# A change to a kernel

A Trainium2 kernel in Tile. Each change is traced through the code before it is run; then its result is given, and at the end why.

## The inputs

From the reference program:

~~~python
kernel_name = 'mk_conv_preact_d2_conv_nhwc64_2f6f09'
~~~

The reference program's inputs, by name, type and shape:

~~~text
x: float32 [1, 512, 512, 64]
L0_conv_sequence_mask: int32 [1, 512]
L0_conv_norm_w: float32 [64]
L0_conv_norm_b: float32 [64]
L0_conv_left_w: float32 [64, 64]
L0_conv_left_b: float32 [64]
L0_conv_right_w: float32 [64, 64]
L0_conv_right_b: float32 [64]
L0_conv_lgate_w: float32 [64, 64]
L0_conv_lgate_b: float32 [64]
L0_conv_rgate_w: float32 [64, 64]
L0_conv_rgate_b: float32 [64]
L0_conv_ogate_w: float32 [64, 64]
L0_conv_ogate_b: float32 [64]
L0_conv_onorm_w: float32 [64]
L0_conv_onorm_b: float32 [64]
L0_conv_out_w: float32 [64, 64]
L0_conv_out_b: float32 [64]
L1_conv_w_real: float32 [64, 64, 12, 12]
L1_conv_w_imag: float32 [64, 64, 12, 12]
~~~

## The kernel

This version passes the check below. Parts that the changes do not touch are left out, as marked.

~~~python
from contextlib import ExitStack
import numpy as np
import concourse.bass as bass
import concourse.tile as tile
from concourse import mybir
from concourse._compat import with_exitstack
F32 = mybir.dt.float32
I32 = mybir.dt.int32
AF = mybir.ActivationFunctionType
ALU = mybir.AluOpType
AX = mybir.AxisListType
PSUM = bass.MemoryType.PSUM
DRAM = bass.MemoryType.DRAM
P = 128
N = 512
C = 64
S = 4
# ... lines 18 to 20 left out
U = RB // 2
# ... lines 22 to 24 left out
EPS = 1e-5
JC = 32
NJ = N // JC
K = 2 * P
AHEAD = 15
# ... lines 30 to 32 left out
def conv_preact_kernel(ctx: ExitStack, tc: tile.TileContext, t: dict):
    nc = tc.nc
    x, out = t["x"], t["out"]
    const = ctx.enter_context(tc.tile_pool(name="const", bufs=1))
    dram = ctx.enter_context(tc.tile_pool(name="dram", bufs=1, space=DRAM))
# ... lines 38 to 53 left out
    with tc.tile_pool(name="ix", bufs=1) as xp, tc.tile_pool(
        name="ixp", bufs=1, space=PSUM
    ) as xps, tc.manual_schedule():
# ... lines 57 to 90 left out
        def mark(sb):
            for b in range(4):
                one = slice(sb * P, (sb + 1) * P)
# ... lines 94 to 114 left out
    def load_weights(pool, queue):
# ... lines 116 to 127 left out
        ):
            raw = pool.tile([P, P], F32, name="raw_" + name)
            b = pool.tile([P, 1], F32, name="v_" + name)
            if not split:
                nc.vector.memset(raw, 0.0)
            for r in range(2):
                for k in range(2):
                    if split or r == k:
                        queue.dma_start(raw[r * C : (r + 1) * C, k * C : (k + 1) * C], t[parts[k] + "_w"])
                queue.dma_start(b[r * C : (r + 1) * C, :], t[parts[r] + "_b"].rearrange("(c o) -> c o", o=1))
            loaded.append((name, *norms[norm], raw, b, C if split else P))
        def steps(keep, room):
            made = {}
            def begin(name, nw, nb, raw, b, k):
                scaled = pool.tile([P, P], F32, name="scaled_" + name, tag="scaled")
                nc.vector.tensor_scalar(scaled, raw, nw, None, ALU.mult)
                ps = made[name] = room()
                nc.tensor.matmul(ps[:, :P], center, scaled, start=True, stop=True)
                nc.tensor.matmul(ps[:, P : P + 1], raw[:k], nb[:k], start=True, stop=True)
            def end(name, nw, nb, raw, b, k):
                ps = made.pop(name)
# ... lines 149 to 195 left out
    def group_norm_affine(keep, sets, each, name, with_mean=lambda: None, with_variance=lambda ab: None, rooms=None):
# ... lines 197 to 199 left out
        with tc.tile_pool(name="gn_" + name, bufs=1) as gp, ExitStack() as own:
            if rooms is None:
                gps = own.enter_context(tc.tile_pool(name="gnp_" + name, bufs=1, space=PSUM))
# ... lines 203 to 227 left out
            rs = rsqrt(gp, var_ps, 1.0 / n, EPS, [P, groups])
            if groups == G:
                nc.vector.tensor_mul(mine[:, 0, :], rs, pick)
                nc.vector.tensor_reduce(ab[:, 0:1], mine[:, 0, :], AX.X, ALU.add)
            else:
                nc.vector.tensor_copy(ab[:, 0:1], rs)
            nc.vector.tensor_mul(ab[:, 1:2], ab[:, 2:3], ab[:, 0:1])
        return ab
    def spectral(ab2, mode):
        with tc.tile_pool(name="sw", bufs=1) as sw, tc.tile_pool(name="sps", bufs=1, space=PSUM) as sps, tc.tile_pool(
            name="spq", bufs=2, space=PSUM
        ) as spq:
# ... lines 240 to 276 left out
            of = sw.tile([P, MODES, P], F32, name="of")
# ... lines 278 to 286 left out
            for hb in range(4):
                hs = slice(hb * P, (hb + 1) * P)
                for part in range(2):
                    for nh in range(2):
                        ns = slice(6 * nh, 6 * nh + 6)
                        ps = spq.tile([P, 6, C], F32, name="q_ps")
                        for k, basis in enumerate(((0, 1), (2, 0))[part]):
                            nc.tensor.matmul(
                                ps, hinv[:, basis, hs], oft[:, ns, k, :], start=(k == 0), stop=(k == 1)
# ... lines 296 to 298 left out
                nc.gpsimd.dma_start(inv_d[:, hs, :].rearrange("n p o -> p n o"), qt[:, hb])
    def general(gc):
# ... lines 301 to 307 left out
        with tc.tile_pool(name="wprep", bufs=1) as wp, tc.tile_pool(name="wps", bufs=2, space=PSUM) as wps:
            for step in load_weights(wp, nc.scalar)[1](gc, lambda: wps.tile([P, P + 1], F32, name="made_ps")):
# ... lines 310 to 315 left out
        with tc.tile_pool(name="mprep", bufs=1) as mp:
# ... lines 317 to 335 left out
        with tc.tile_pool(name="st1", bufs=1) as sp:
            stats = sp.tile([P, G, NCH, 6], F32, name="stats1")
            with tc.tile_pool(name="st1x", bufs=3) as xp:
# ... lines 339 to 354 left out
        def layer_norm_sums(ps_pool, sq_pool, var, u, src):
            cps = ps_pool.tile([P, N], F32, name="center_ps", tag="a")
            nc.tensor.matmul(cps, center, src, start=True, stop=True)
            sq = sq_pool.tile([P, N], F32, name="sq")
            nc.scalar.activation(sq, cps, AF.Square)
            for b in range(4):
                nc.tensor.matmul(var[:, u, b, :], sq[:, b * P : (b + 1) * P], avg_h, start=True, stop=True)
        def layer_norm_rstd(pool, var):
# ... lines 363 to 366 left out
            rs = pool.tile([P, U * 4 * 2], F32, name="ln_rs")
            nc.vector.reciprocal(rs, sd)
            rb = pool.tile([P, U * 4 * 2, C], F32, name="ln_rb")
            nc.gpsimd.tensor_copy(rb, rs.unsqueeze(2).to_broadcast([P, U * 4 * 2, C]))
# ... lines 371 to 378 left out
        with tc.tile_pool(name="bx", bufs=3) as xp, tc.tile_pool(name="bg", bufs=3) as gp, tc.tile_pool(
            name="bw", bufs=3
        ) as wk, tc.tile_pool(name="bo", bufs=2) as op, tc.tile_pool(name="bpa", bufs=3, space=PSUM) as pa, tc.tile_pool(
            name="bpv", bufs=1, space=PSUM
        ) as pv, tc.tile_pool(name="bpp", bufs=4, space=PSUM) as pp:
# ... lines 384 to 394 left out
            def proj_out(q, gt, rb):
                og = op.tile([P, U * N], F32, name="o_ogate")
                res = [op.tile([P, U * N], F32, name=f"o_sides{a}") for a in range(2)]
                for u in range(U):
                    xn = wk.tile([P, N], F32, name="xn")
                    layer_norm_scale(pa, xn, unit(gt, u), unit(rb, u))
                    def project(k):
                        pair = []
                        for a in range(2):
                            h = slice(a * C, (a + 1) * C)
                            ps = pp.tile([P, N], F32, name=k + "_ps", tag="p")
                            nc.tensor.matmul(ps, weights[k][h], xn[h], start=True, stop=True)
                            pair.append(ps)
                        return pair
                    sigs = []
                    for gps in project("gates"):
                        sig = wk.tile([P, N], F32, name="sig")
                        nc.scalar.activation(sig, gps, AF.Sigmoid, bias=biases["gates"])
                        sigs.append(sig)
                    for a, sps in enumerate(project("sides")):
# ... lines 415 to 429 left out
        with tc.tile_pool(name="cin", bufs=3) as ip, tc.tile_pool(name="cout", bufs=3) as op, tc.tile_pool(
            name="cps", bufs=6, space=PSUM
        ) as pp:
            for c in range(C):
                lt = ip.tile([P, 4, 2, HALF], F32, name="lt")
                rt = ip.tile([P, 4, 2, HALF], F32, name="rt")
                for side, dst in enumerate((lt, rt)):
# ... lines 437 to 457 left out
        with tc.tile_pool(name="st2", bufs=1) as sp:
            stats = sp.tile([P, G, NB, 6], F32, name="stats2")
            with tc.tile_pool(name="dx", bufs=3) as xp, tc.tile_pool(name="dt", bufs=3) as tp, tc.tile_pool(
                name="dg", bufs=2
            ) as gp, tc.tile_pool(name="dw", bufs=3) as wk, tc.tile_pool(
                name="dpa", bufs=3, space=PSUM
            ) as pa, tc.tile_pool(name="dpv", bufs=1, space=PSUM) as pv, tc.tile_pool(
                name="dpp", bufs=3, space=PSUM
            ) as pp, tc.tile_pool(name="dpf", bufs=1, space=PSUM) as pf:
# ... lines 467 to 479 left out
                        on = wk.tile([P, N], F32, name="on")
# ... lines 481 to 510 left out
        with tc.tile_pool(name="ex", bufs=4) as xp, tc.tile_pool(name="ei", bufs=4) as ip, tc.tile_pool(
            name="eps", bufs=6, space=PSUM
# ... lines 513 to 524 left out
    def compact(fc):
# ... lines 526 to 530 left out
        tiles = x.rearrange("o h (k j) c -> (o h k) (j c)", k=NJ)
# ... lines 532 to 542 left out
        def slots_of(engine, jc, first=0, last=JC):
            regs = []
            for k in range(first, last, 16):
                _, some = nc.values_load_multi_w_load_instructions(
# ... lines 547 to 552 left out
        xc = held.enter_context(tc.tile_pool(name="xc", bufs=1)).tile([P, K + 1, 2, C], F32, name="xc")
# ... lines 554 to 566 left out
        center_x = fc.tile([P, P], F32, name="center_x")
        gate_x = fc.tile([P, P], F32, name="gate_x")
        with tc.tile_pool(name="wt", bufs=1) as cp:
            with tc.tile_pool(name="f1", bufs=1) as sp, tc.tile_pool(name="f1x", bufs=2) as xp, tc.tile_pool(
                name="f1y", bufs=4
            ) as yp, tc.tile_pool(name="f1p", bufs=6, space=PSUM) as pt, tc.manual_schedule():
                loaded, _ = load_weights(cp, nc.sync)
                mkp = ExitStack()
                mk = mkp.enter_context(tc.tile_pool(name="mk", bufs=1, space=PSUM))
                made = mk.tile([P, 4, P], F32, name="made_w")
# ... lines 577 to 579 left out
                def scale_weights(i):
                    name, nw, nb, raw, b, k = loaded[i]
                    scales[i] = cp.tile([P, P], F32, name="scaled_" + name, tag="scaled")
                    nc.scalar.mul(scales[i], raw, nw)
                def center_weights(i):
                    name, nw, nb, raw, b, k = loaded[i]
                    nc.tensor.matmul(made[:, i, :], center, scales.pop(i), start=True, stop=True)
                    nc.tensor.matmul(made_b[:, i : i + 1], raw[:k], nb[:k], start=True, stop=False)
                    nc.tensor.matmul(made_b[:, i : i + 1], ident, b, start=False, stop=True)
                def keep_weights():
                    for i, (name, nw, nb, raw, b, k) in enumerate(loaded):
                        weights[name] = raw if i < 2 else fc.tile([P, P], F32, name="w_" + name)
                        nc.scalar.copy(weights[name], made[:, i, :])
# ... lines 593 to 598 left out
                def turn_wide(i):
                    nc.tensor.matmul(made[:, i, :], scales.pop(i), ident, start=True, stop=True)
                def keep_wide():
                    for i, name in enumerate(("ogate", "out")):
                        rows_of[name] = fc.tile([P, C], F32, name="bias_row_" + name)
                        nc.scalar.copy(rows_of[name], made[:, i, :C])
                    nc.scalar.copy(mask_s, made[:, 2:4, :].rearrange("p b k -> p (b k)"))
# ... lines 606 to 609 left out
                def fetch_tile(jc):
                    xg = xp.tile([P, 2, JC, C], F32, name="xg")
                    xgs[jc] = xg, [xg[:, 0], xg[:, 1]] + [yp.tile([P, JC, C], F32, name="yg") for _ in range(2)]
                    for r, part in enumerate(xgs[jc][1]):
                        gather(part.rearrange("p j c -> p (j c)"), tiles, src_i, r, jc)
                def keep(engine, copy, jc, first, last):
                    for j, slot in enumerate(slots_of(engine, jc, first, last), first):
# ... lines 617 to 653 left out
            def load_sides(c, rows=slice(0, P)):
                for k, (name, src) in enumerate((("left", left_d), ("right", right_d))):
# ... lines 656 to 663 left out
            with tc.tile_pool(name="fn", bufs=3) as np_, tc.tile_pool(name="fw", bufs=2) as wk, tc.tile_pool(
                name="fr", bufs=3
            ) as rp, tc.tile_pool(name="fg", bufs=1) as sp, tc.tile_pool(name="fo", bufs=5) as op, tc.tile_pool(
                name="fpt", bufs=2, space=PSUM
            ) as pt, tc.tile_pool(name="fpp", bufs=1, space=PSUM) as pp, tc.tile_pool(
                name="fpc", bufs=1, space=PSUM
            ) as pc, tc.manual_schedule():
# ... lines 671 to 693 left out
                def centered(q):
                    if q % 2 == 0 or q >= lead:
                        cps = spare("cc_ps")
                    else:
                        cps = spare("rc_ps") if q < 7 else pp.tile([P, N], F32, name=four[(q - 7) // 2])
                    cps = cps.rearrange("p (i c) -> p i c", c=C)
                    for i in range(4):
                        nc.tensor.matmul(
                            cps[:, 2 * i : 2 * i + 2, :], gts(q)[:, i * P : (i + 1) * P], center, start=True, stop=True
                        )
                    sq = wk.tile([P, 8, C], F32, name="sqc")
                    nc.scalar.activation(sq, cps, AF.Square)
                    k, n = divmod(q, QB)
                    if n == 0:
                        totals[k] = rp.tile([P, QB * 8], F32, name="total")
                    return sq, totals[k].rearrange("p (r n i) -> p n i r", r=2, n=QB)[:, n]
# ... lines 710 to 712 left out
                def spread(k):
# ... lines 714 to 720 left out
                    for o in (slice(0, N), slice(N, QB * N)) if k == 0 else (slice(0, QB * N),):
                        for r in range(2):
                            h = slice(r * C, (r + 1) * C)
# ... lines 724 to 730 left out
                def project(q, k):
                    made = [pp.tile([P, N], F32, name=f"{k}_c{r}") for r in range(2)]
                    for r, ps in enumerate(made):
                        h = slice(r * C, (r + 1) * C)
                        nc.tensor.matmul(ps, weights[k][h], xns[q][h], start=True, stop=True)
                    return made
# ... lines 737 to 746 left out
                prepare += [lambda: nc.vector.tensor_scalar(center_x, center, ab1[:, 0:1], None, ALU.mult)]
                prepare += [lambda: nc.vector.tensor_scalar(gate_x, weights["ogate"], ab1[:, 0:1], None, ALU.mult)]
# ... lines 749 to 756 left out
                for q in range(-lead - 1, groups):
# ... lines 758 to 780 left out
                    if live(lead):
                        sq, total = centered(q + lead)
# ... lines 783 to 791 left out
                    if live(lead):
                        nc.vector.tensor_reduce(
                            total, sq.rearrange("p (i r) c -> p i r c", r=2), AX.X, ALU.add
# ... lines 795 to 797 left out
                    if live(0):
                        for side, dst in enumerate((left_d, right_d)):
# ... lines 800 to 803 left out
                        if q >= groups - 4:
                            load_sides(q - groups + 4, slice(0, early_rows))
        with held:
            with tc.tile_pool(name="ti", bufs=5) as ip, tc.tile_pool(name="tt", bufs=3) as tp, tc.tile_pool(
                name="to", bufs=4
            ) as op, tc.tile_pool(name="tpt", bufs=5, space=PSUM) as ps_t, tc.tile_pool(
                name="tpo", bufs=3, space=PSUM
            ) as ps_o, tc.manual_schedule():
                turned_c, sides_c = {}, {}
                def turn_sides(c):
                    for name in ("left", "right"):
                        raw = raws.pop((name, c))
                        tps = turned_c[name, c] = ps_t.tile([P, 2, K], F32, name="side_ps")
                        for kb in range(2):
                            for b in range(2):
                                nc.tensor.transpose(
                                    tps[:, kb, b * P : (b + 1) * P], raw[:, b, kb * P : (kb + 1) * P], ident
# ... lines 821 to 846 left out
                for c in range(4):
                    load_sides(c, slice(early_rows, P))
# ... lines 849 to 857 left out
            SIZE = 8
            LEAD = 13
            RING = 5
            first = K * 2 // 64
            total_g = (first + len(units)) * SIZE
            with tc.manual_schedule(), tc.tile_pool(name="late", bufs=1) as lp:
                sets = chunk_sets(lp, 8)
                col_basis = lp.tile([P, 4, M2], F32, name="col_basis")
                nc.scalar.dma_start(col_basis, t["c_table"][:, :, 2:])
                turn = lp.tile([P, P], F32, name="turn")
                nc.scalar.dma_start(turn, t["c_turn"])
                last_basis = lp.tile([P, 8, M2], F32, name="last_basis")
                nc.scalar.dma_start(last_basis, t["c_last_basis"])
                last_mask = lp.tile([P, M2], F32, name="last_mask")
                nc.scalar.dma_start(last_mask, t["c_last_mask"])
                sums = lp.tile([P, MODES, M2], F32, name="sums")
                nc.vector.memset(sums, 0.0)
                def place(i):
                    return places[:, i * 64 * C : (i + 1) * 64 * C].rearrange("p (n c) -> p n c", c=C)
                wide = places[:, 3 * 64 * C : 3 * 64 * C + C * MODES * MODES].rearrange("p (a b) -> p a b", a=C)
                parts = wide.rearrange("p a b -> p (a b)").rearrange("p (k f) -> p k f", k=2)
                modes_t = places[:, 7 * 64 * C : 7 * 64 * C + M2 * C].rearrange("p (m c) -> p m c", c=C)
                def columns(h, pool):
                    q = P if h < 3 else P - JC
                    by = modes_t.rearrange("p (m k) c -> p m (k c)", k=2)
                    ps = pool.tile([P, 4, P], F32, name="t_ps").rearrange("p i k -> p (i k)")[:, : MODES * M2]
                    ps = ps.rearrange("p (m n) -> p m n", m=MODES)
                    for m in range(MODES):
                        nc.tensor.matmul(ps[:, m, :], by[:q, m, :], col_basis[:q, h, :], start=h < 3 or m == 0, stop=h < 3)
                    if h < 3:
                        nc.vector.tensor_add(sums, sums, ps)
                    return ps
                def fetch(h):
                    q = P if h < 3 else P - JC
                    (nc.scalar if h == 3 else nc.sync).dma_start(modes_t[:q], modes_d[h * P : h * P + q])
                spread_e = places[:, 7 * 64 * C - 8 * 2 * MODES * M2 : 7 * 64 * C]
                spread_e = spread_e.rearrange("p (j k m n) -> p j k m n", j=8, k=2, m=MODES)
                def prepare(some):
                    for i in some:
                        nc.scalar.mul(spread_e[:, :, i // MODES, i % MODES, :], last_basis, last_mask[:, i : i + 1])
                free = 3 * 64 * C + C * MODES * MODES
                buffers = [place(7)[:, JC:], places[:, free : free + JC * C].rearrange("p (n c) -> p n c", c=C)]
                buffers += [place(2)[:, r * JC : (r + 1) * JC] for r in range(2)]
                ranked = [h.rearrange("s (k j) c -> (s k) (j c)", k=NJ // 2) for h in x1_h]
                tiles_left = [(jc, b) for jc in range(NJ) for b in range(4)]
                fetched = {}
                def fetch_rows(i):
                    jc, b = tiles_left[i]
                    fetched[jc, b] = buffers[i % AHEAD]
                    gather(fetched[jc, b].rearrange("p j c -> p (j c)"), ranked[jc // 8], dst_i, b, jc % 8)
                ends = []
                transposed = ExitStack()
                ps_t = transposed.enter_context(tc.tile_pool(name="np_t", bufs=2, space=PSUM))
                with tc.tile_pool(name="np_x", bufs=LEAD + 2) as tp, tc.tile_pool(name="np_q", bufs=2) as sqp, tc.tile_pool(
                    name="np_s", bufs=3
                ) as small, tc.tile_pool(name="oz", bufs=4) as zp, tc.tile_pool(
                    name="o1", bufs=1
                ) as s1, tc.tile_pool(name="np_n", bufs=1, space=PSUM) as ps_n, tc.tile_pool(name="opf", bufs=1, space=PSUM) as ps_f, ExitStack() as products:
                    ps_y = products.enter_context(tc.tile_pool(name="np_b", bufs=2, space=PSUM))
                    ps_c = ps_w = None
                    both = lp.tile([P, P], F32, name="both")
                    for h in range(2):
                        hs = slice(h * C, (h + 1) * C)
                        nc.vector.tensor_copy(both[hs, :C], center[hs, hs])
                        nc.vector.tensor_copy(both[hs, C:], weights["out"][hs, hs])
                    scratch = ps_n.tile([P, 4, P], F32, name="scratch")
                    sum_ps = [scratch[:, 3, i * G : (i + 1) * G] for i in range(2)]
                    bias_ps = {"out": scratch[:, 2, :C], "ogate": scratch[:, 2, C:]}
                    for name, ps in bias_ps.items():
                        nc.vector.tensor_copy(ps, rows_of[name])
                    totals = [scratch[:, i, : SIZE * 8] for i in range(2)]
                    factors = [scratch[:, i, SIZE * 8 :] for i in range(2)]
                    eps = lp.tile([P, 1], F32, name="eps")
                    nc.vector.memset(eps, EPS)
                    xts, rss, sqs, us, zs, fs, st = {}, {}, {}, {}, {}, {}, {}
                    last = len(units) - 1
                    products_t = [place(6).rearrange("p n c -> p (n c)")[:, i * 2 * N : (i + 1) * 2 * N] for i in range(4)]
                    def x_of(k):
                        return place(order[k % RING])
                    def load_product(q):
                        for h in range(2):
                            nc.sync.dma_start(
                                products_t[q % 4][h * C : (h + 1) * C],
                                tri_d.rearrange("c j i -> c (j i)")[:, (2 * q + h) * 2 * N : (2 * q + h + 1) * 2 * N],
                            )
                    def transpose(s):
                        k, n = divmod(s, SIZE)
                        if k < first:
                            return
                        flat = x_of(k - first).rearrange("p n c -> p (n c)")
                        tps = ps_t.tile([P, 4, P], F32, name="t_ps")
                        for i in range(4):
                            o = (8 * n + 2 * i) * C
# ... lines 951 to 964 stand in the diff
                        for i in range(4):
                            for h in range(2):
                                hs = slice(h * C, (h + 1) * C)
                                nc.tensor.matmul(ps[:, h, i, :], of[hs, i, :], both[hs], start=True, stop=True)
                        xts[s] = tp.tile([P, 4, P], F32, name="xt_c")
                        return ps
                    def raw(s):
                        return xts[s].rearrange("p h (i c) -> p (h i) c", c=C).rearrange("p (h i) c -> p h i c", h=2)
                    def of_pair(t, e):
                        return t.rearrange("p (h e i) c -> p h e i c", h=2, e=2)[:, :, e]
                    def squared(s, cps):
                        n = s % SIZE
                        if n % 2 == 0:
                            sqs[s // 2] = sqp.tile([P, 16, C], F32, name="sq_c")
                        sq = sqs[s // 2][:, 8 * (n % 2) : 8 * (n % 2) + 8, :]
                        if s >= first * SIZE:
                            nc.scalar.activation(sq, cps, AF.Square)
                        else:
                            nc.scalar.activation(of_pair(sqs[s // 2], n % 2), cps[:, :, :, :C], AF.Square)
                            nc.scalar.copy(raw(s), cps[:, :, :, C:])
                    def summed(s):
                        k, n = divmod(s, SIZE)
                        nc.vector.tensor_reduce(
                            totals[k % 2][:, 8 * (n - 1) : 8 * (n + 1)], sqs.pop(s // 2), AX.X, ALU.add
                        )
                    def root(k):
                        rss[k] = small.tile([P, SIZE * 8], F32, name="rs_n")
                        nc.scalar.activation(rss[k], totals[k % 2], AF.Sqrt, bias=eps, scale=1.0 / C)
                    def load(k, r):
                        jc, half = units[k]
                        gather(
                            x_of(k)[:, r * JC : (r + 1) * JC].rearrange("p j c -> p (j c)"), tiles, src_i, 2 * half + r, jc
                        )
                    def load_u(jc):
                        us[jc] = place(5 + jc % 2).rearrange("p (j r) c -> p j r c", r=2)
                        for j, slot in enumerate(slots_of(mybir.EngineType.SP, jc)):
                            nc.sync.dma_start(us[jc][:, j], u_d[:, bass.ds(slot, 1)].rearrange("p o r c -> p (o r) c"))
                    def gated(k, c):
                        jc, half = units[k]
                        if half == 0:
                            u = us[jc][:, 16 * (c % 2) : 16 * (c % 2) + 16, c // 2, :]
                        else:
                            u = rows_of["out"].unsqueeze(1).to_broadcast([P, 16, C])
                        nc.gpsimd.tensor_mul(zs[k, c], zs[k, c], u)
                    def added(k, c):
                        xr = x_of(k)[:, 16 * c : 16 * c + 16, :]
                        nc.gpsimd.tensor_add(xr, xr, zs.pop((k, c)))
                    def finished():
                        z = zs.pop((last, 3))
                        made = [ps_c.tile([P, 8, C], F32, name="c_ps") for _ in range(2)]
                        for i, ps in enumerate(made):
                            u = bias_ps["out"].unsqueeze(1).to_broadcast([P, 8, C])
                            nc.vector.tensor_mul(ps, z[:, 8 * i : 8 * i + 8, :], u)
                        for i, ps in enumerate(made):
                            xr = x_of(last)[:, 48 + 8 * i : 56 + 8 * i, :]
                            nc.vector.tensor_add(xr, xr, ps)
                    def store(k, r):
                        jc, half = units[k]
                        b = 2 * half + r
                        nc.sync.dma_start(
                            x1_h[jc // 8][b * P : (b + 1) * P, (jc % 8) * JC : (jc % 8 + 1) * JC, :].rearrange("p j c -> p (j c)"),
                            x_of(k)[:, r * JC : (r + 1) * JC].rearrange("p j c -> p (j c)"),
                        )
                    def transform(k, r):
                        jc, half = units[k]
                        if k % 2 == 0 and r == 0:
                            fs[jc] = ps_f.tile([P, N], F32, name="f_ps")
                        for g in range(4):
                            o = r * JC + 8 * g
                            nc.tensor.matmul(
                                fs[jc][32 * g : 32 * g + 32, :], hb[:, 2 * half + r, :],
                                x_of(k)[:, o : o + 8, :].rearrange("p j c -> p (j c)"),
                                start=(k % 2 == 0 and r == 0), stop=(k % 2 == 1 and r == 1), tile_position=(0, 32 * g),
                            )
                    def save(jc):
                        ft = places[:, 7 * 64 * C + M2 * C : 7 * 64 * C + 32 * C].rearrange("p (j c) -> p j c", c=C)
                        nc.scalar.copy(ft.rearrange("p j c -> p (j c)"), fs.pop(jc))
                        if jc == NJ - 1:
                            ps = ends[0].rearrange("p m n -> p (m n)")
                            for j in range(8):
                                for k in range(2):
                                    e = spread_e[:, j, k].rearrange("p m n -> p (m n)")
                                    nc.tensor.matmul(
                                        ps[k * C : (k + 1) * C], ft[:, j, :], e,
                                        start=False, stop=(j == 7), tile_position=(0, k * C),
                                    )
                            return
                        for g in range(4):
                            o = jc * JC + 8 * g
                            queue = nc.scalar if jc == NJ - 2 else nc.sync
                            queue.dma_start(modes_d[o : o + 8].rearrange("j m c -> m j c"), ft[32 * g : 32 * g + M2])
                    def statistics(k, groups):
                        if k % 4 == 0 and 0 in groups:
                            st[k // 4] = s1.tile([P, G, 4, 6], F32, name="stats2c", bufs=2)
                        for g in groups:
                            nc.vector.bn_stats(st[k // 4][:, g, k % 4, :], x_of(k)[:, :, 2 * g : 2 * g + 2])
                    def join_means(i):
                        means, m2, n, _ = chunks(sets, st[i])
                        nc.vector.tensor_reduce(sum_ps[0], means, AX.X, ALU.add)
                        nc.vector.tensor_reduce(sum_ps[1], m2, AX.X, ALU.add)
                        less_mean(means, sum_ps[0], n)
                    def join_squares(i):
                        means = chunks(sets, st[i])[0]
                        nc.scalar.activation(means, means, AF.Square)
                        nc.scalar.copy(sets[0][:, :, i], sum_ps[0])
                    def join_rest(i):
                        means, _, _, count = chunks(sets, st[i])
                        between = s1.tile([P, G], F32, name="between")
                        nc.vector.tensor_reduce(between, means, AX.X, ALU.add)
                        nc.vector.scalar_tensor_tensor(
                            sets[1][:, :, i], sum_ps[1], 1.0 / count, between, ALU.mult, ALU.add
                        )
                    loaded = 0
                    for s in range(-LEAD, total_g + 2 * SIZE):
                        k, n = divmod(s, SIZE)
                        v = k - first
                        def held(i):
                            return 0 <= v - i < len(units)
                        while loaded < K // 8 and 2 * loaded - LEAD - 5 <= s:
                            load_product(loaded)
                            loaded += 1
                        if s + LEAD < total_g:
                            transpose(s + LEAD)
                        wps = cps = None
                        if s + LEAD - 1 == first * SIZE:
# ... lines 1090 to 1100 stand in the diff
                            i, c = (0, n // 2 - 1) if n >= 2 else (1, 3)
                            if held(i):
                                nc.scalar.activation(zs[v - i, c], zs[v - i, c], AF.Sigmoid)
                        if n == 5 and 0 <= k + 1 < first + len(units):
                            root(k + 1)
                        if cps is not None:
                            squared(s + LEAD - 1, cps)
                        if n == 5 and held(1) and v % 2 == 0:
                            save(units[v - 1][0])
                        if n == 3 and held(2) and v % 4 == 1:
                            join_squares(v // 4 - 1)
                        if n % 2 == 1:
                            i, c = (0, (n - 3) // 2) if n >= 3 else (1, 3)
                            if held(i) and (v - i, c) != (last, 3):
                                gated(v - i, c)
                            elif held(i):
                                finished()
                        else:
                            i, c = (0, (n - 4) // 2) if n >= 4 else (1, 2 + n // 2)
                            if held(i) and (v - i, c) != (last, 3):
                                added(v - i, c)
                        if EARLY <= v + 3 < len(units):
                            if n == 3:
                                load(v + 3, 0)
                            if n == 6:
                                load(v + 3, 1)
                        if (v, n) in ((last - 2, 3), (last - 1, 3), (last, 3)):
                            fetch_rows(len(fetched))
                        if v == last and 2 <= n < 6:
                            prepare(range(6 * n - 12, 6 * n - 6))
                        if n >= 3 and held(1):
                            statistics(v - 1, range(4 * (n - 3), 4 * (n - 2)))
                        if n < 3 and held(2):
                            statistics(v - 2, range(4 * (n + 5), 4 * (n + 6)))
                        if held(2) and v % 4 == 1:
                            if n == 2:
                                join_means(v // 4 - 1)
                            if n == 4:
                                join_rest(v // 4 - 1)
                        if 0 <= s + LEAD - 2 < total_g and (s + LEAD - 2) % 2 == 1:
                            summed(s + LEAD - 2)
                        if n == 7 and k + 1 in rss:
                            nc.vector.reciprocal(factors[(k + 1) % 2] if k + 1 < first else rss[k + 1], rss[k + 1])
                        if wps is not None:
                            c, odd = divmod(n, 2)
                            if not odd:
                                z = zp.tile([P, 16, C], F32, name="z_t")
                            if k < first:
                                rs = factors[k % 2][:, 16 * c : 16 * c + 16].rearrange("p (h e i) -> p h e i", h=2, e=2)
                                rs = rs[:, :, odd].unsqueeze(3).to_broadcast([P, 2, 4, C])
                                nc.vector.tensor_mul(of_pair(z, odd), wps, rs)
                            else:
                                rs = rss[k][:, 8 * n : 8 * n + 8].unsqueeze(2).to_broadcast([P, 8, C])
                                nc.vector.tensor_mul(z[:, 8 * odd : 8 * odd + 8, :], wps, rs)
                            if odd:
                                if k < first:
                                    bias = rows_of["out"].unsqueeze(1).to_broadcast([P, 16, C])
                                    nc.gpsimd.tensor_add(z, z, bias)
                                else:
                                    nc.vector.tensor_add(z, z, bias_ps["ogate"].unsqueeze(1).to_broadcast([P, 16, C]))
                                if k < first:
                                    j = JC * k + 8 * c
                                    nc.sync.dma_start(
                                        u_d[:, j : j + 8].rearrange("p j r c -> p (j r c)"), z.rearrange("p n c -> p (n c)")
                                    )
                                else:
                                    zs[v, c] = z
                        if n == 7 and held(0) and v < last:
                            store(v, 0)
                        if n == 3 and held(1) and v - 1 < last:
                            store(v - 1, 1)
                        if n == 6 and v - 1 == last:
                            for r in range(2):
                                store(last, r)
                        if s == first * SIZE:
                            load_u(0)
                        if n == 4 and v % 2 == 0 and 0 <= v < len(units) - 2:
                            load_u(v // 2 + 1)
                        if n == 6 and v % 8 == 0 and 0 < v < len(units):
                            fetch(v // 8 - 1)
                        if n == 6 and v % 8 == 3 and 8 < v < len(units):
                            columns(v // 8 - 1, ps_t)
                        if (v, n) == (last, 2):
                            fetch(3)
                        if (v, n) == (last, 7):
                            ends.append(columns(3, ps_t))
                        i = s - (first + last - 1) * SIZE - 3
                        if 0 <= i < 8:
                            o = slice(i * C // 8, (i + 1) * C // 8)
                            for part, name in enumerate(("w_real", "w_imag")):
                                nc.sync.dma_start(
                                    wide[part * C : (part + 1) * C, o], t[name][:, o].rearrange("c o m n -> c o (m n)")
                                )
                with tc.tile_pool(name="lq", bufs=1) as qp, tc.tile_pool(name="lx0", bufs=1) as xp0, tc.tile_pool(
                    name="lx1", bufs=1
                ) as xp1, tc.tile_pool(name="lx2", bufs=1) as xp2:
                    xps = (xp0, xp1, xp2)
                    picks = qp.tile([P, MODES, 3 * 36], F32, name="picks")
                    for i, xp in enumerate(xps):
                        buffers += [xp.tile([P, JC, C], F32, name=f"lx_t{i}_{j}") for j in range((2, 2, 1)[i])]
                        if i > 0:
                            buffers += [place(i - 1)[:, r * JC : (r + 1) * JC] for r in range(2)]
                    spare = places[:, 7 * 64 * C - 8 * 2 * MODES * M2 : 7 * 64 * C]
                    buffers += [spare[:, i * JC * C : (i + 1) * JC * C].rearrange("p (n c) -> p n c", c=C) for i in range(2)]
                    for i in range(len(fetched), AHEAD):
                        if i == 8:
                            nc.gpsimd.memset(picks, 0.0)
                        fetch_rows(i)
                    pick4 = qp.tile([P, 4], F32, name="pick4")
                    nc.scalar.dma_start(pick4, t["c_pick4"])
                    rinv = qp.tile([P, 4, P], F32, name="rinv")
                    nc.scalar.dma_start(rinv, t["c_rinv"])
                    col_inv = qp.tile([P, 2, 4, P], F32, name="col_inv")
                    nc.scalar.dma_start(col_inv, t["c_col_inv"])
                    with tc.tile_pool(name="sps", bufs=1, space=PSUM) as sps:
# ... lines 1216 to 1223 left out
                        def join_modes(ab):
                            nc.vector.tensor_add(v[:, 0], sums[:, :, :MODES], turned[:, :, MODES:])
                            nc.vector.tensor_sub(v[:, 1], turned[:, :, :MODES], sums[:, :, MODES:])
                            for k in range(2):
                                h = slice(k * C, (k + 1) * C)
# ... lines 1229 to 1257 left out
                    def back_columns(jb, pq, pt, first):
                        it = parts[:, jb // 2, : 256 * 16].rearrange("p (j o) -> p j o", o=16)
                        for g2 in range(2):
                            pair = [pq.tile([P, 4, 2, C], F32, name="q_ps")[:, :3] for _ in range(2)]
                            for part in range(2):
                                for i in range(2):
                                    g = 2 * g2 + i
                                    h = slice(32 * g, 32 * g + M2)
# ... lines 1266 to 1269 left out
                            for i in range(2):
                                g = 2 * g2 + i
                                src = pair[i].rearrange("p m k o -> p (m k) o")
                                for k, q in enumerate(qs):
                                    dst = q[:, :, 6 * g : 6 * g + 6].rearrange("p o r -> p r o")
                                    o = k * C // 2
                                    if first and i == 0:
# ... lines 1277 to 1279 left out
                        for o4 in range(4):
# ... lines 1281 to 1285 left out
                            if first and o4 % 2 == 0:
# ... lines 1287 to 1289 left out
                    with tc.tile_pool(name="lpq0", bufs=4, space=PSUM) as pq, tc.tile_pool(
                        name="lpt0", bufs=4, space=PSUM
                    ) as pt:
                        back_columns(0, pq, pt, True)
                    with tc.tile_pool(name="lpq", bufs=2, space=PSUM) as pq, tc.tile_pool(
                        name="lpt", bufs=2, space=PSUM
                    ) as pt, tc.tile_pool(name="lps", bufs=4, space=PSUM) as pp:
                        for jc in range(NJ):
                            for b in range(4):
# ... lines 1299 to 1301 left out
                                for g in range(4):
                                    ps = pp.tile([P, JC, 16], F32, name="l_ps")
                                    h = slice(32 * g, 32 * g + M2)
# ... lines 1305 to 1308 left out
                                    group.append(ps)
                                for g, ps in enumerate(group):
                                    os_ = slice(16 * g, 16 * g + 16)
# ... lines 1312 to 1316 left out
                                ahead = 4 * jc + b + AHEAD
                                if ahead < len(tiles_left):
                                    fetch_rows(ahead)
# ... lines 1320 to 1322 left out
    with tc.If(rows_with_mask < K + 1) as few:
        with tc.tile_pool(name="fconst", bufs=1) as fc:
            compact(fc)
    with few.Else():
        with tc.tile_pool(name="gconst", bufs=1) as gc:
            general(gc)
def _constants():
    half = np.arange(P) // C
    same = half[:, None] == half[None, :]
# ... lines 1332 to 1347 left out
    for part, rows_ in enumerate(((c.T, -s.T), (s.T, c.T))):
# ... lines 1349 to 1352 left out
    made = {
# ... lines 1354 to 1374 left out
    return {k: np.ascontiguousarray(v, dtype=np.float32) for k, v in made.items()}
# ... lines 1376 to 1390 left out
~~~

## The check

Each version is built for the chip and then run in the instruction-level simulator with its race detector on. The run must end, and the outputs must be finite and agree with the reference within bounds. A version can fail by a data race, a semaphore race, a deadlock, NaN or inf, wrong values, a read of memory that it has not written, or a refusal by the build. The simulator fills memory that was never written with NaN and refuses most reads of bytes that still belong to an earlier tile. Tile gives a tile its slot at its first write; tiles of one tag take their slots in the order in which the code first writes them, while other ready work may be reordered; a deadlock over slots is found when the kernel is built. The race detector takes semaphore waits and drains, with what follows from them, as order. Queue order serves between TensorE's matmuls and transposes, except in the row-tile case below; on another engine it does not order a compute instruction's write after an earlier compute instruction's read, whatever the distance. It also counts as data races, when nothing orders them, two engines on one PSUM bank and 32-partition quadrant, reads included; two matmuls from different row tiles of one tiling mode into one bank and quadrant; and two Pool instructions in which different Q7 cores both read or both write the same 16 partitions, the cores being counted from each operand's start partition. A wait on an engine's compute instruction covers its earlier compute instructions. Most reads of SBUF or PSUM bytes last written under another tensor's name are refused, padding included.

## Change 1, to the kernel above

~~~diff
--- before.py
+++ after.py
@@ -951,14 +951,18 @@
                             nc.tensor.transpose(tps[:, i, :], flat[:, o : o + P], ident)
                         xts[s] = tp.tile([P, 4, P], F32, name="xt_c")
                         nc.scalar.activation(xts[s], tps, AF.Identity, bias=ab1[:, 2:3])
-                    def times(pool, name, s, w):
-                        ps = pool.tile([P, 8, C], F32, name=name)
+                    def times(jobs):
+                        made = [pool.tile([P, 8, C], F32, name=name) for pool, name, _, _ in jobs]
                         for i in range(4):
-                            nc.tensor.matmul(ps[:, 2 * i : 2 * i + 2, :], xts[s][:, i, :], w, start=True, stop=True)
-                        return ps
+                            for e in range(2):
+                                for k, (_, _, s, w) in enumerate(jobs):
+                                    h = (e + k) % 2
+                                    hs = slice(h * C, (h + 1) * C)
+                                    nc.tensor.matmul(
+                                        made[k][:, 2 * i + h, :], xts[s][hs, i, :], w[hs, hs], start=True, stop=True
+                                    )
+                        return made
                     def centered(s):
-                        if s >= first * SIZE:
-                            return times(ps_c, "c_ps", s, center_x)
                         ps = ps_y.tile([P, 2, 4, P], F32, name="y_ps")
                         q, e = divmod(s, 2)
                         of = products_t[q % 4][:, e * N : (e + 1) * N].rearrange("p (i k) -> p i k", i=4)
@@ -1090,11 +1094,24 @@
                             products.close()
                             ps_c = products.enter_context(tc.tile_pool(name="np_c", bufs=2, space=PSUM))
                             ps_w = products.enter_context(tc.tile_pool(name="np_w", bufs=2, space=PSUM))
+                        jobs = []
                         if 0 <= s < total_g:
-                            wps = raw(s) if k < first else times(ps_w, "w_ps", s, gate_x)
+                            if k < first:
+                                wps = raw(s)
+                            else:
+                                jobs.append((ps_w, "w_ps", s, gate_x))
+                        ahead = s + LEAD - 1
+                        if first * SIZE <= ahead < total_g:
+                            jobs.append((ps_c, "c_ps", ahead, center_x))
+                        elif 0 <= ahead < first * SIZE:
+                            cps = centered(ahead)
+                        made = times(jobs)
+                        if jobs and jobs[-1][2] == ahead:
+                            cps = made[-1]
+                        if jobs and jobs[0][2] == s:
+                            wps = made[0]
+                        if 0 <= s < total_g:
                             del xts[s]
-                        if 0 <= s + LEAD - 1 < total_g:
-                            cps = centered(s + LEAD - 1)
                         if n in (0, 4) and held(1):
                             transform(v - 1, n // 4)
                         if n % 2 == 0:
~~~

### Trace

1. The diff, hunk by hunk.
- Hunk 1: `times` takes a list of jobs and allocates one `[P, 8, C]` PSUM tile per job. Each full matmul becomes two half matmuls, `made[k][:, 2 * i + h, :]` from `xts[s][hs, i, :]` and `w[hs, hs]`, with `h = (e + k) % 2`. `centered` loses its `s >= first * SIZE` branch. Touched: tags `w_ps` and `c_ps`, pools `np_w` and `np_c` (bufs=2), `xt_c`, `center_x`, `gate_x`.
- Hunk 2: the loop collects `jobs` for `s` (gate) and `ahead = s + LEAD - 1` (centre), calls `times(jobs)` once, picks `cps` and `wps` from the result, then deletes `xts[s]`.

2. Numbers. `K = 256`, so `first = 512 // 64 = 8` and `first * SIZE = 64`. `LEAD = 13`, so `ahead = s + 12`. A tile `[128, 8, 64]` fp32 is 8 × 64 × 4 = 2048 bytes per partition, one whole bank. All eight slices `2 * i + h` of one job land in that bank.

3. Job selection by trip.
- s = -13: `ahead = -1`, no job, `times([])` emits nothing.
- s = -12 to 51: `ahead` is 0 to 63, `cps = centered(ahead)`, `jobs` is empty, and from s = 0 `wps = raw(s)`.
- s = 52: `ahead == 64`, `ps_c` and `ps_w` are opened just above, `jobs` holds only the `c_ps` job. `jobs[-1][2] == 64 == ahead` sets `cps`; `jobs[0][2] == 64` differs from 52, so `wps` stays `raw(52)`.
- s = 52 to 63: one job each.
- s = 64 to `total_g - 13`: two jobs, `w_ps` at k = 0 and `c_ps` at k = 1.
- s = `total_g - 12` to `total_g - 1`: only the `w_ps` job; `jobs[-1][2] == s` is not `ahead`, so `cps` stays `None`.
Each trip gets the same `wps` and `cps` sources as before. The `k` in `enumerate(jobs)` is local to `times` and leaves the loop's `k` alone.

4. Is `xts[ahead]` written before it is read? `transpose(s + LEAD)` writes `xts[64]` at s = 51 through `nc.scalar.activation(xts[s], tps, AF.Identity, ...)`, all 128 partitions and four blocks. The first half matmul reads it at s = 52. `del xts[s]` now follows `times(jobs)`, so the dictionary lookup of `xts[s]` succeeds.

5. Legality of the new operands. The stationary operand `xts[s][hs, i, :]` is `[64, 128]`, the moving operand `w[hs, hs]` is `[64, 64]`, and the output is `[128, 64]` from PSUM partition 0. Both inputs start at the same partition, 0 for h = 0 and 64 for h = 1. The Trainium skill, "TensorE: Matmul & The Clock Gate", says the row tile position follows the start partition of the two inputs, at 0, 32, 64 or 96. So h = 0 runs in the row tile at 0 and h = 1 in the row tile at 64, both in one 64-row, 128-column mode. Both positions are allowed.

6. Values. The old matmul contracted 128 partitions against the whole of `w`; columns `h * C` onward gave slice `2 * i + h`. The new one contracts only half `h`. The two agree if `center_x` and `gate_x` are block-diagonal. They come from `center` and `weights["ogate"]` scaled per partition by `ab1[:, 0:1]`. `load_weights` zeroes `raw` when `not split` and loads only `r == k` blocks, which fits. The definition of `center` and the `split` value for `ogate` are left out, so this stays unsettled.

7. PSUM written-bits. Every matmul has `start=True, stop=True` and writes its own 64 columns. A start clears bits, not data, and nothing accumulates, so earlier slices survive. All eight slices are written over i = 0..3, e = 0..1 for either k.

8. Row tiles and banks, first trip with a job, s = 52, one job at k = 0, `c_ps` in one bank, call it A:
- i = 0, e = 0: h = 0, row tile 0, writes A columns 0 to 63, partitions 0 to 127.
- i = 0, e = 1: h = 1, row tile 64, writes A columns 64 to 127, partitions 0 to 127.
These are neighbours on TensorE, from different row tiles, into the same bank and all four quadrants. Does anything order them? Both read only `xts[64]` and `center_x`. A wait for those inputs falls before the first matmul and says nothing of its completion. No instruction between them waits on TensorE. The Trainium skill, "PSUM — Partial Sum Buffer", states that different row tiles cannot use one bank at the same time, that software must synchronise them, and that two such writes into one bank and quadrant raise the collision error. Under Tile two TensorE instructions get queue order only, and the check excludes queue order across row tiles. The pair is unordered, and the pattern repeats for i = 1, 2, 3.

9. Middle trip, s = 64, `w_ps` in bank W and `c_ps` in bank A or its second slot:
- e = 0: k = 0, h = 0, row tile 0 into W; k = 1, h = 1, row tile 64 into the `c_ps` bank.
- e = 1: k = 0, h = 1, row tile 64 into W; k = 1, h = 0, row tile 0 into the `c_ps` bank.
The sequence runs (row 0, W), (row 64, C), (row 64, W), (row 0, C). Adjacent pairs differ either in bank or not in row tile, which is what the swap aims at. Yet the first and third write W from different row tiles, with one matmul between and no wait. The check counts semaphore waits and drains as order, not distance, so this pair conflicts too, as do the second and fourth.

10. Last trips. At s = `total_g - 1` only `w_ps` remains, and the order alternates row 0 and row 64 into one bank back to back, exactly as in step 8.

11. Compare the printed row-tiled code that passes. `project` allocates one tile per half, `pp.tile([P, N], F32, name=f"{k}_c{r}")`. The `y_ps` tile `[P, 2, 4, P]` is 4096 bytes with `h` outermost, so each half has its own bank. The new `made[k]` interleaves the halves inside 2048 bytes and has no such separation.

12. Slots and space. Tile shapes, tags and `bufs` are unchanged, so the bank count is too. In a two-job trip `w_ps` is first written at e = 0, k = 0 and `c_ps` just after. The earlier tiles of each tag are released by readers in earlier trips: `squared` for `cps`, `tensor_mul` for `wps`. No slot waits on a later instruction, so no cycle forms.

13. Readers. `squared` on ScalarE reads only the `c_ps` tile and the VectorE `tensor_mul` only the `w_ps` tile, each after Tile's wait on the matmuls writing it. No new two-engine bank pair appears there.

14. Weighing. The build should accept the operands and find no slot cycle. The row-tile conflict of step 8 follows from the printed lines on every schedule once `compact` runs, first at s = 52, before any value reaches the output. Which branch of `tc.If(rows_with_mask < K + 1)` the inputs take is not shown; if `general` ran, the changed code would not execute. The open block-diagonal question would show only later, as wrong values. The forecast is a data race on the `c_ps` bank between the h = 0 and h = 1 matmuls.

Verdict before the run: it fails with a data race (chance of passing: 7 in 100).

### Result

The version failed with a data race.

~~~text
PsumBankConflict: PSUM bank conflict (core 0): PE WRITE(c_ps_9254) and the earlier PE WRITE(c_ps_9254) both use PSUM bank 4, partitions 0-31, and nothing orders them: the earlier instruction is PE instruction #3137 and engine PE is only synchronized with PE instructions through #3132. PSUM collision: two Tensor Engine matmuls from different row tiles (stationary operands at SBUF partitions 0 and 64, tiling mode 64x128) write the same PSUM bank quadrant (partitions 0-127 and 0-127) without ordering. The PE array runs different row tiles of one tiling mode concurrently; on trn2 this is NRT error 1004 (PSUM_COLLISION) at 4 or more fp32 columns per matmul and silently wrong sums at 1-2 columns.
Prior Instruction I-9255 :  PE Matmult wait:S[Activation_49]>=1214 out=[dt.float32@c_ps_9254_set:[[512, 128], [1, 64]]] in=[dt.float32@center_x_219_set:[[128, 64], [1, 64]], dt.float32@xt_c_9223_set:[[512, 64], [1, 128]]] start_tensor_calc=True stop_tensor_calc=True tile_size=(64, 128) tile_position=(0, 0)  update:S[PE_49]++1
Current Instruction I-9256 :  PE Matmult out=[dt.float32@c_ps_9254_set+64:[[512, 128], [1, 64]]] in=[dt.float32@center_x_219_set+8256:[[128, 64], [1, 64]], dt.float32@xt_c_9223_set+32768:[[512, 64], [1, 128]]] start_tensor_calc=True stop_tensor_calc=True tile_size=(64, 128) tile_position=(64, 0)  update:S[PE_49]++1
~~~

## Trying a fix

Step 8 found it: I-9255 (h = 0, rows from 0) and I-9256 (h = 1, rows from 64, output +64) fill one `c_ps` tile in bank 4 unordered. Each row tile gets its own bank; with four available, both jobs share a two-bank tile split by `h`.

~~~diff
--- before.py
+++ after.py
@@ -915,5 +915,5 @@
                 ) as s1, tc.tile_pool(name="np_n", bufs=1, space=PSUM) as ps_n, tc.tile_pool(name="opf", bufs=1, space=PSUM) as ps_f, ExitStack() as products:
                     ps_y = products.enter_context(tc.tile_pool(name="np_b", bufs=2, space=PSUM))
-                    ps_c = ps_w = None
+                    ps_c = None
                     both = lp.tile([P, P], F32, name="both")
                     for h in range(2):
@@ -953,14 +953,16 @@
                         nc.scalar.activation(xts[s], tps, AF.Identity, bias=ab1[:, 2:3])
                     def times(jobs):
-                        made = [pool.tile([P, 8, C], F32, name=name) for pool, name, _, _ in jobs]
+                        if not jobs:
+                            return []
+                        ps = ps_c.tile([P, 2, 8, C], F32, name="c_ps")
                         for i in range(4):
                             for e in range(2):
-                                for k, (_, _, s, w) in enumerate(jobs):
+                                for k, (s, w) in enumerate(jobs):
                                     h = (e + k) % 2
                                     hs = slice(h * C, (h + 1) * C)
                                     nc.tensor.matmul(
-                                        made[k][:, 2 * i + h, :], xts[s][hs, i, :], w[hs, hs], start=True, stop=True
+                                        ps[:, h, 4 * k + i, :], xts[s][hs, i, :], w[hs, hs], start=True, stop=True
                                     )
-                        return made
+                        return [ps[:, :, 4 * k : 4 * k + 4, :] for k in range(len(jobs))]
                     def centered(s):
                         ps = ps_y.tile([P, 2, 4, P], F32, name="y_ps")
@@ -983,5 +985,5 @@
                         sq = sqs[s // 2][:, 8 * (n % 2) : 8 * (n % 2) + 8, :]
                         if s >= first * SIZE:
-                            nc.scalar.activation(sq, cps, AF.Square)
+                            nc.scalar.activation(sq.rearrange("p (i h) c -> p h i c", h=2), cps, AF.Square)
                         else:
                             nc.scalar.activation(of_pair(sqs[s // 2], n % 2), cps[:, :, :, :C], AF.Square)
@@ -1016,5 +1018,6 @@
                     def finished():
                         z = zs.pop((last, 3))
-                        made = [ps_c.tile([P, 8, C], F32, name="c_ps") for _ in range(2)]
+                        both_ps = ps_c.tile([P, 2, 8, C], F32, name="c_ps")
+                        made = [both_ps[:, i] for i in range(2)]
                         for i, ps in enumerate(made):
                             u = bias_ps["out"].unsqueeze(1).to_broadcast([P, 8, C])
@@ -1094,5 +1097,4 @@
                             products.close()
                             ps_c = products.enter_context(tc.tile_pool(name="np_c", bufs=2, space=PSUM))
-                            ps_w = products.enter_context(tc.tile_pool(name="np_w", bufs=2, space=PSUM))
                         jobs = []
                         if 0 <= s < total_g:
@@ -1100,14 +1102,14 @@
                                 wps = raw(s)
                             else:
-                                jobs.append((ps_w, "w_ps", s, gate_x))
+                                jobs.append((s, gate_x))
                         ahead = s + LEAD - 1
                         if first * SIZE <= ahead < total_g:
-                            jobs.append((ps_c, "c_ps", ahead, center_x))
+                            jobs.append((ahead, center_x))
                         elif 0 <= ahead < first * SIZE:
                             cps = centered(ahead)
                         made = times(jobs)
-                        if jobs and jobs[-1][2] == ahead:
+                        if jobs and jobs[-1][0] == ahead:
                             cps = made[-1]
-                        if jobs and jobs[0][2] == s:
+                        if jobs and jobs[0][0] == s:
                             wps = made[0]
                         if 0 <= s < total_g:
@@ -1168,6 +1170,8 @@
                                 nc.vector.tensor_mul(of_pair(z, odd), wps, rs)
                             else:
-                                rs = rss[k][:, 8 * n : 8 * n + 8].unsqueeze(2).to_broadcast([P, 8, C])
-                                nc.vector.tensor_mul(z[:, 8 * odd : 8 * odd + 8, :], wps, rs)
+                                rs = rss[k][:, 8 * n : 8 * n + 8].rearrange("p (i h) -> p h i", h=2)
+                                rs = rs.unsqueeze(3).to_broadcast([P, 2, 4, C])
+                                zh = z[:, 8 * odd : 8 * odd + 8, :].rearrange("p (i h) c -> p h i c", h=2)
+                                nc.vector.tensor_mul(zh, wps, rs)
                             if odd:
                                 if k < first:
~~~

Index `h` now picks a 2048-byte bank, so each bank takes one row tile and queue order suffices inside it. Two slots of two banks replace two pools of two, keeping eight banks in all. ScalarE and VectorE now read one tile's banks; Tile should order them, as it does for `scratch`. The permuted views keep the order `2 * i + h`. The block-diagonal question for `center` and `ogate` remains, yet a pass is likely. Chance of passing: 86 in 100.

The patched version passed the check.

The pass confirms that giving each half its own bank removes the conflict, and that the permuted views keep the values within bounds; no hunk was tested alone, and the patched version was not run on a chip. The half matmuls and their alternation stay. Given up is the separation of gate and centre results: in a two-job trip they share banks, so ScalarE's square and VectorE's multiply cannot overlap there.

## Why change 1 failed

The rule, from the message and from the Trainium skill, "PSUM — Partial Sum Buffer": different row tiles of one tiling mode may not write one bank and quadrant without synchronization, and queue order does not supply it. Before the change, `times` contracted all 128 partitions in each matmul, so no two row tiles met in a bank and queue order sufficed. The fault is one of the chip too (not run there): at 64 columns per matmul the page gives error 1004.

The trace in hindsight. Step 8 decided it, and it holds: the conflict lies inside one `c_ps` tile, between its first two half matmuls. Step 6 left the block-diagonal question open because the definition of `center` and the value of `split` are left out; the patched version keeps `w[hs, hs]` and passes, which settles it within the check's bounds. Step 14's doubt about the `tc.If` branch is settled, since `c_ps` and `xt_c` belong to `compact`. The failing run stopped before step 9's two-job conflict and step 10's single-job order could show.

To carry over. When a full-array matmul is split by rows into row tiles of one tiling mode, compute the bank of each part's output and check that no PSUM bank and quadrant is written from different row tiles without a semaphore wait or drain that orders the writes; alternating the issue order between tiles orders nothing.
